# A change to a kernel

A Trainium2 kernel in Tile for eight cores. Each change is traced through the code before it is run; then its result is given, and at the end why.

## The inputs

From the reference program:

~~~python
kernel_name = 'mk_hybrid_d1_jaxref_r8_6378d1'
~~~

The reference program's inputs, by name, type and shape, before any split over the cores:

~~~text
L0_attn_a_x: bfloat16 [2, 1024, 512]
L0_attn_a_bv_q: bfloat16 [4, 128]
L0_attn_a_bv_k: bfloat16 [4, 128]
L0_attn_a_bv_v: bfloat16 [4, 128]
L0_attn_b_Wqkv: bfloat16 [512, 544]
L0_attn_b_Wo: bfloat16 [512, 512]
L0_ffn_weight: bfloat16 [512, 512]
L0_ffn_bias: bfloat16 [512]
L0_ffn_gate_w: bfloat16 [8, 512]
L0_ffn_in_channel_scale: bfloat16 [8, 512]
L0_ffn_out_channel_scale: bfloat16 [8, 512]
~~~

## The kernel

This version passes the check below. Parts that the changes do not touch are left out, as marked.

~~~python
import numpy as np
import ml_dtypes
import concourse.bass as bass
from concourse import mybir
BF = mybir.dt.bfloat16
F32 = mybir.dt.float32
I32 = mybir.dt.int32
AF = mybir.ActivationFunctionType
OP = mybir.AluOpType
AX = mybir.AxisListType
EPS = 1e-5
NEG = -1e30
QLIM2 = 225.0
KLIM2 = 16.0
GROUPS = [list(range(8))]
def input_shard_spec():
    return {"L0_attn_a_x": ("core_a", None, None)}
def _tables():
# ... lines 19 to 22 left out
        for ii in range(32):
            own[pid, 4 * ii + j, ii] = 1.0
        for r in range(32):
            for p in range(128):
                jj, ii = p // 32, p % 32
                if 4 * ii + jj > 4 * r + j:
                    for g in range(4):
                        own[pid, 32 * g + r, 32 + p] = NEG
                if p > 4 * r + j:
                    own[pid, r, 160 + p] = NEG
        kk = np.arange(512)
        kpos = 128 * (kk // 128) + 4 * (kk % 32) + (kk % 128) // 32
        qpos = 4 * np.arange(128) + j
        own[pid, :, 288:800] = np.where(kpos[None, :] > qpos[:, None], NEG, 0.0)
    com = np.zeros((128, 260 + 1024 + 2048 + 1024), np.float32)
    com[:, 0:128] = np.eye(128)
    rr = np.zeros((128, 4, 32))
    for p in range(128):
        rr[p, :, p % 32] = 1.0
    com[:, 128:256] = rr.reshape(128, 128)
    for p in range(128):
        if p % 32 < 16:
            com[p, 256 + p // 32] = 1.0
    kc = np.zeros((128, 8, 128))
    qc = np.zeros((128, 2, 8, 128))
    sm = np.zeros((128, 8, 128))
    slopes = np.array([2.0 ** (-0.25 * (h + 1)) for h in range(32)], np.float64).astype(np.float32)
    hi = slopes.astype(bf).astype(np.float32)
    lo = (slopes - hi).astype(bf).astype(np.float32)
    p = np.arange(128)
    klo = 4 * (p % 32) + p // 32
    for g in range(4):
        b = 32 * g + 16
        for kb in range(8):
            kc[b + 0, kb] = 128 * kb
            kc[b + 1, kb] = 128 * kb
            kc[b + 2, kb] = klo
            kc[b + 3, kb] = klo
            kc[b + 4, kb] = 1.0
            kc[b + 5, kb] = 1.0
        for m in range(8):
            h = 4 * m + g
            qc[b + 0, :, m] = hi[h]
            qc[b + 1, :, m] = lo[h]
            qc[b + 2, :, m] = hi[h]
            qc[b + 3, :, m] = lo[h]
            for hf in range(2):
                qc[b + 4, hf, m] = -slopes[h] * 4 * (128 * hf + np.arange(128))
            sm[h, m, b + 5] = 1.0
    com[:, 260:1284] = kc.reshape(128, 1024)
    com[:, 1284:3332] = qc.reshape(128, 2048)
    com[:, 3332:4356] = sm.reshape(128, 1024)
    return own.astype(bf), com.astype(bf)
def kernel(tc, ins, outs):
    nc = tc.nc
    own_np, com_np = _tables()
    own_d = nc.inline_tensor(own_np, name="own_tab")
    com_d = nc.inline_tensor(com_np, name="com_tab")
    idf_np = np.zeros((128, 130), np.float32)
    idf_np[:, 0:128] = np.eye(128)
    idf_np[:, 128] = (np.arange(128) % 32) < 16
    idf_np[:, 129] = 0.25 * idf_np[:, 128]
    idf_d = nc.inline_tensor(idf_np, name="idf_tab")
    x_in = ins["L0_attn_a_x"]
    with tc.sbuf_pool(name="sb", bufs=1) as sb, tc.sbuf_pool(name="wk", bufs=2) as wk, tc.sbuf_pool(
        name="pp", bufs=6
    ) as pp, tc.psum_pool(name="psc", bufs=2) as psc, tc.psum_pool(name="pav", bufs=2) as pav, tc.psum_pool(
        name="pgen", bufs=2
    ) as pgen:
        pidg = nc.gpsimd.partition_id()
        own = sb.tile([128, 800], BF, name="own")
        nc.gpsimd.dma_start(out=own[:], in_=own_d[bass.ds(pidg, 1)].squeeze(0))
        b4g = nc.gpsimd.snap((pidg // 4) * 4)
# ... lines 96 to 101 stand in the diff
        nc.sync.dma_start(out=x[:, 0:1], in_=xr[:, 0:1])
        nc.scalar.dma_start(out=x[:, 1:2], in_=xr[:, 1:2])
        nc.sync.dma_start(out=x[:, 2:4], in_=xr[:, 2:4])
        nc.scalar.dma_start(out=com[:, 0:260], in_=com_d[:, 0:260])
        idf = sb.tile([128, 130], F32, name="idf")
        bvr = sb.tile([4, 3, 128], BF, name="bvr")
        for i, k in enumerate("qkv"):
            nc.sync.dma_start(out=bvr[:, i], in_=ins["L0_attn_a_bv_" + k][:, :])
# ... lines 110 to 127 stand in the diff
        bib = sb.tile([128, 512], BF, name="bib")
        nc.sync.dma_start(out=bib[:], in_=ins["L0_ffn_bias"][:].partition_broadcast(128))
        ident = com[:, 0:128]
        RM = com[:, 128:256].rearrange("p (a b) -> p a b", a=4)
        gsel = com[:, 256:260]
        KC = com[:, 260:1284].rearrange("p (k c) -> p k c", k=8)
        QC = com[:, 1284:3332].rearrange("p (f m q) -> p f m q", f=2, m=8)
        SELM = com[0:32, 3332:4356].rearrange("p (m c) -> p m c", m=8)
        SEL = own[:, 0:32]
        LB = own[:, 32:160]
        LA = own[:, 160:288]
        MASKN = own[:, 288:800]
        nhalf = sb.tile([128, 8], F32, name="nhalf")
        nc.gpsimd.memset(nhalf[:], -0.5)
        onesb = sb.tile([128, 128], BF, name="onesb")
        nc.vector.memset(onesb[:], 1.0)
        ones512 = sb.tile([128, 128], BF, name="ones512")
        nc.vector.memset(ones512[:], 1.0 / 512.0)
        onesf = sb.tile([128, 1], F32, name="onesf")
        nc.vector.memset(onesf[:], 1.0)
        wqp = sb.tile([128, 4, 32, 32], BF, name="wqp")
        wkv = sb.tile([128, 4, 4, 32], BF, name="wkv")
        kvc = sb.tile([128, 4, 32], BF, name="kvc")
        rmask = idf[:, 128:129]
# ... lines 152 to 157 stand in the diff
        kT = sb.tile([128, 4, 8, 128], BF, name="kT")
        qT = sb.tile([128, 4, 2, 128], BF, name="qT")
        xqT = sb.tile([128, 4, 2, 128], BF, name="xqT")
        ab = sb.tile([4, 3], F32, name="ab")
        bsg = sb.tile([4, 3, 128], F32, name="bsg")
        cT = sb.tile([128, 3, 4], F32, name="cT")
        def binds():
            for i in range(3):
                nc.vector.tensor_reduce(ab[:, i : i + 1], bvr[:, i], axis=AX.X, op=OP.add, apply_absolute_value=True)
            nc.vector.tensor_scalar(ab[:], ab[:], 1.0 / 128.0, None, op0=OP.mult)
            nc.vector.tensor_scalar(bsg[:], bvr[:], 0.0, 2.0, op0=OP.is_ge, op1=OP.mult)
            nc.vector.tensor_scalar(bsg[:], bsg[:], -1.0, None, op0=OP.add)
            for i in range(3):
                nc.vector.tensor_scalar(bsg[:, i], bsg[:, i], ab[:, i : i + 1], None, op0=OP.mult)
            pt = gen([128, 3, 4])
            for i in range(3):
                nc.tensor.transpose(pt[:, i], bsg[:, i], idf[0:4, 0:4])
# ... lines 175 to 208 stand in the diff
                    qT[:, h, hf].rearrange("p (t i) -> p t i", t=4), own_cols, cT[:, 0, h : h + 1], None, op0=OP.mult
                )
            pr = gen([128, 4, 4, 32])
            for t in range(4):
# ... lines 213 to 224 stand in the diff
                info = []
                for z in range(2):
                    kb = kb2 + z
                    q0 = max(0, 32 * (kb - 4 * hf))
                    n = 128 - q0
                    diag = kb >= 4 * hf
                    pv = ps[:, z, 0 : 4 * n].rearrange("p (h q) -> p h q", h=4)
                    for h in range(4):
                        nc.tensor.matmul(pv[:, h], lhsT=kT[:, h, kb], rhs=qT[:, h, hf, q0:128], start=(h == 0), stop=False, skip_group_check=True)
                    if diag:
                        nc.tensor.matmul(pv[:, :, 0:32], lhsT=LA[0:32], rhs=RM[0:32], start=False, stop=True, skip_group_check=True)
                    info.append((kb, q0, n))
                if info[0][2] == info[1][2]:
                    nc.scalar.activation(P[:], ps[:], AF.Tanh, scale=SC)
                else:
# ... lines 240 to 277 stand in the diff
            for b in range(4):
# ... lines 279 to 306 stand in the diff
            nc.vector.scalar_tensor_tensor(nv[:, 0:1], ss[:, 0:1], ss[:, 0:1], ss[:, 1:2], op0=OP.mult, op1=OP.subtract)
            nc.vector.tensor_scalar(nv[:, 1:2], nv[:, 0:1], -1.0, EPS, op0=OP.mult, op1=OP.add)
# ... lines 309 to 347 stand in the diff
            hT = wk.tile([128, 4, 128], BF, name="hT")
            nc.vector.tensor_tensor(hT[:], xc[:], pi[:], op=OP.mult)
            po = gen([128, 4, 128], name="po")
            if natural:
                nc.tensor.matmul(po[:].rearrange("p a b -> p (a b)"), lhsT=rT[:, 1], rhs=ocs[:], start=True, stop=True)
            else:
                for b in range(4):
# ... lines 355 to 360 stand in the diff
                    nc.tensor.matmul(pmn[:].rearrange("p a b -> p (a b)"), lhsT=hT[:, b], rhs=wbT[:, b], start=(b == 0), stop=(b == 3))
            else:
                for ob in range(4):
                    for b in range(4):
                        nc.tensor.matmul(pmn[:, ob], lhsT=wbT[:, b, 128 * ob : 128 * ob + 128], rhs=hT[:, b], start=(b == 0), stop=(b == 3))
# ... lines 366 to 376 stand in the diff
        KU = sb.tile([128, 8, 128], BF, name="KU")
# ... lines 378 to 394 stand in the diff
            nc.vector.tensor_tensor(k2[:], kn[:], kn[:], op=OP.mult)
# ... lines 396 to 405 stand in the diff
                    for b in range(4):
                        h = 16 * mh + 4 * m
                        w = wqp[:, b, h : h + 4].rearrange("p g c -> p (g c)")
                        nc.tensor.matmul(pq[:, m], lhsT=w, rhs=xT[:, b], start=(b == 0), stop=(b == 3))
# ... lines 410 to 452 stand in the diff
                mx = wk.tile([128, 32, 2], F32, name="mxn")
                for c in range(hf + 1):
                    for h in range(32):
                        m, g = h // 4, h % 4
                        rows = slice(32 * g, 32 * g + 32)
                        pt = psc.tile([128, 2, 512], F32, name="pt", tag="sc")
                        nc.tensor.matmul(
                            pt[:, 0], lhsT=QT[rows, hf, m], rhs=KU[rows, 4 * c : 4 * c + 4].rearrange("p k q -> p (k q)"), start=True, stop=True
                        )
                        if c == hf:
                            sm = wk.tile([128, 512], F32, name="smn")
                            nc.vector.tensor_tensor(sm[:], pt[:, 0], MASKN, op=OP.add)
                            nc.vector.reduce_max(mx[:, h, c : c + 1], sm[:], axis=AX.X)
                        else:
                            nc.vector.reduce_max(mx[:, h, c : c + 1], pt[:, 0], axis=AX.X)
                if hf == 1:
                    nc.vector.tensor_tensor(mx[:, :, 0], mx[:, :, 0], mx[:, :, 1], op=OP.max)
                nm = wk.tile([128, 32], BF, name="nmn")
                nc.vector.tensor_scalar(nm[:], mx[:, :, 0], -1.0, None, op0=OP.mult)
                ptn = gen([32, 128], BF, name="ptn")
                nc.tensor.transpose(ptn[:], nm[:], ident)
                nmT = wk.tile([32, 128], BF, name="nmT")
                nc.vector.tensor_copy(nmT[:], ptn[:])
                for mh in range(2):
                    pmx = gen([128, 4, 128], name="pmx")
                    for m in range(4):
# ... lines 479 to 485 stand in the diff
            for kb in range(4 * hf + 4):
                q0 = max(0, 32 * (kb - 4 * hf))
                items += [(kb, q0, m0, m1) for m0, m1 in ([(0, 4), (4, 8)] if q0 < 64 else [(0, 8)])]
            def scores(it):
                kb, q0, m0, m1 = it
                n = 128 - q0
                w = (m1 - m0) * n
                diag = kb >= 4 * hf
                Ps = []
                for gp in range(2):
# ... lines 496 to 502 stand in the diff
                        for z in range(2):
# ... lines 504 to 514 stand in the diff
                for ma in range(m0, m1, 4):
                    for g in range(4):
                        nc.tensor.matmul(
                            av[ma // 4][32 * g : 32 * g + 32, :, q0:128],
                            lhsT=VA[:, kb],
                            rhs=Ps[g // 2][:, g % 2, (ma - m0) * n : (ma - m0 + 4) * n].rearrange("p (m q) -> p m q", q=n),
                            start=(kb == 0),
                            stop=(kb == last_kb),
                            skip_group_check=True,
# ... lines 524 to 535 stand in the diff
                if mh == 0:
                    nc.vector.tensor_copy(ar[:], av[mh][:])
                else:
# ... lines 539 to 544 stand in the diff
            nc.vector.tensor_tensor(at[:], pT[:, :, :, 0:16], rec[:].unsqueeze(3).to_broadcast([128, 8, 4, 16]), op=OP.mult)
            pa = gen([128, 4, 128], BF, name="pa")
            for b in range(4):
# ... lines 548 to 560 stand in the diff
                (recv,) = cc.sems
                inc = cc.remote_dma_broadcast_einops(EO[hf][:], xo[:].rearrange("p a b -> p (a b)"), remote_sem=recv, repeat="R p f -> S p R f")
                cc.wait_inc(recv, inc, acquire=[EO[hf][:]])
            o = outs[0][:, :, :].rearrange("b (h i j) d -> h i b (j d)", h=2, j=4)
            for b in range(2):
# ... lines 566 to 591 stand in the diff
~~~

## The check

Each version is built for the chip and then run in the instruction-level simulator with its race detector on. The run must end, and the outputs must be finite and agree with the reference within bounds. A version can fail by a data race, a semaphore race, a deadlock, NaN or inf, wrong values, a read of memory that it has not written, or a refusal by the build. The simulator fills memory that was never written with NaN and refuses most reads of bytes that still belong to an earlier tile. Tile gives a tile its slot at its first write; tiles of one tag take their slots in the order in which the code first writes them, while other ready work may be reordered; a deadlock over slots is found when the kernel is built.

## Change 1, to the kernel above

~~~diff
--- before.py
+++ after.py
@@ -96,6 +96,8 @@
         pidv = nc.vector.partition_id()
         b4v = nc.vector.snap((pidv // 4) * 4)
         jv = nc.vector.snap(pidv % 4)
+        pida = nc.scalar.partition_id()
+        b4a = nc.scalar.snap((pida // 4) * 4)
         x = sb.tile([128, 8, 512], BF, name="x")
         com = sb.tile([128, 4356], BF, name="com")
         xr = x_in[0].rearrange("(n p) d -> p n d", p=128)
@@ -110,18 +112,18 @@
         nc.scalar.dma_start(out=idf[:], in_=idf_d[:, :])
         nc.sync.dma_start(out=x[:, 4:6], in_=xr[:, 4:6])
         nc.sync.dma_start(out=x[:, 6:8], in_=xr[:, 6:8])
+        wqr = sb.tile([128, 4, 544], BF, name="wqr")
+        nc.sync.dma_start(out=wqr[:], in_=ins["L0_attn_b_Wqkv"][:, :].rearrange("(n p) d -> p n d", p=128))
         gwr = sb.tile([8, 512], BF, name="gwr")
         nc.sync.dma_start(out=gwr[:], in_=ins["L0_ffn_gate_w"][:, :])
         wraw = sb.tile([128, 4, 512], BF, name="wraw")
         nc.sync.dma_start(out=wraw[:], in_=ins["L0_ffn_weight"][:, :].rearrange("(n p) d -> p n d", p=128))
+        bir = sb.tile([4, 128], BF, name="bir")
+        nc.sync.dma_start(out=bir[:], in_=ins["L0_ffn_bias"][:].rearrange("(b p) -> b p", b=4))
         ics = sb.tile([8, 512], BF, name="ics")
         nc.sync.dma_start(out=ics[:], in_=ins["L0_ffn_in_channel_scale"][:, :])
         ocs = sb.tile([8, 512], BF, name="ocs")
         nc.sync.dma_start(out=ocs[:], in_=ins["L0_ffn_out_channel_scale"][:, :])
-        bir = sb.tile([4, 128], BF, name="bir")
-        nc.sync.dma_start(out=bir[:], in_=ins["L0_ffn_bias"][:].rearrange("(b p) -> b p", b=4))
-        wqr = sb.tile([128, 4, 544], BF, name="wqr")
-        nc.sync.dma_start(out=wqr[:], in_=ins["L0_attn_b_Wqkv"][:, :].rearrange("(n p) d -> p n d", p=128))
         nc.sync.dma_start(out=com[:, 260:4356], in_=com_d[:, 260:4356])
         wo = sb.tile([128, 4, 512], BF, name="wo")
         nc.sync.dma_start(out=wo[:], in_=ins["L0_attn_b_Wo"][:, :].rearrange("(n p) c -> p n c", p=128))
@@ -152,6 +154,12 @@
         kmask = idf[:, 129:130]
         VA = sb.tile([128, 8, 32], BF, name="VA")
         nc.gpsimd.memset(VA[:], 1.0)
+        wz = sb.tile([128, 512], BF, name="wz")
+        nc.vector.memset(wz[:], 0.0)
+        scratch = pav.tile([128, 512], F32, name="scratch", tag="av")
+        def warm(n, src):
+            for _ in range(n):
+                nc.tensor.matmul(scratch[:], lhsT=wz[:, 0:128], rhs=src, start=True, stop=True)
         def gen(shape, dt=F32, name="g"):
             return pgen.tile(shape, dt, name=name, tag="gen")
         xn = sb.tile([128, 8, 512], BF, name="xn")
@@ -175,34 +183,43 @@
             nc.vector.tensor_copy(cT[:], pt[:])
             nc.vector.tensor_tensor(cT[:, 0], cT[:, 0], cT[:, 1], op=OP.mult)
             nc.vector.tensor_scalar(cT[:, 2], cT[:, 2], 0.5, None, op0=OP.mult)
+        SC = 4.0 * 128 ** (-0.5) / 2.0
         def ln0(hf):
+            st = []
             for t2 in range(0, 4, 2):
                 bs = wk.tile([128, 2, 6], F32, name="bs")
                 mv = wk.tile([128, 2, 2], F32, name="mv")
                 for t in range(2):
                     nc.vector.bn_stats(bs[:, t], x[:, 4 * hf + t2 + t])
+                for t in range(2):
                     nc.vector.bn_aggr(mv[:, t], bs[:, t])
                 ve = wk.tile([128, 2], F32, name="ve0")
                 nc.vector.tensor_scalar(ve[:], mv[:, :, 1], EPS, None, op0=OP.add)
                 r = wk.tile([128, 2], F32, name="r0")
                 nc.gpsimd.tensor_tensor(r[:], ve[:], nhalf[:, 0:2], op=OP.pow)
+                st.append((mv, r))
+                yield
+            for t2 in range(0, 4, 2):
+                mv, r = st[t2 // 2]
+                kb = 4 * hf + t2
                 nm = wk.tile([128, 2], F32, name="nm0")
                 nc.vector.scalar_tensor_tensor(nm[:], mv[:, :, 0], -1.0, r[:], op0=OP.mult, op1=OP.mult)
                 for t in range(2):
-                    kb = 4 * hf + t2 + t
-                    if t == 0:
-                        nc.scalar.activation(xn[:, kb], x[:, kb], AF.Identity, scale=r[:, t : t + 1], bias=nm[:, t : t + 1])
+                    if hf == 0:
+                        nc.vector.tensor_scalar(xn[:, kb + t], x[:, kb + t], r[:, t : t + 1], nm[:, t : t + 1], op0=OP.mult, op1=OP.add)
                     else:
-                        nc.vector.tensor_scalar(xn[:, kb], x[:, kb], r[:, t : t + 1], nm[:, t : t + 1], op0=OP.mult, op1=OP.add)
-        def transA(hf):
-            for t2 in range(0, 4, 2):
-                kb = 4 * hf + t2
+                        nc.scalar.activation(xn[:, kb + t], x[:, kb + t], AF.Identity, scale=r[:, t : t + 1], bias=nm[:, t : t + 1])
                 pk = psc.tile([128, 2, 4, 128], BF, name="pk", tag="sc")
                 for t in range(2):
                     for h in range(4):
                         nc.tensor.transpose(pk[:, t, h], xn[:, kb + t, 128 * h : 128 * h + 128], ident)
+                if hf == 0:
+                    warm(2, xn[:, kb + 1])
+                yield
                 nc.scalar.copy(kT[:, :, kb], pk[:, 0])
                 nc.vector.tensor_copy(kT[:, :, kb + 1], pk[:, 1])
+                yield
+        def attnA(hf, res):
             for h in range(4):
                 own_cols = kT[:, h, 4 * hf : 4 * hf + 4].rearrange("p t (i f) -> p t i f", f=4)[:, :, :, bass.ds(jv, 1)].squeeze(3)
                 nc.vector.tensor_scalar(
@@ -213,12 +230,19 @@
                 kb = 4 * hf + t
                 for h in range(4):
                     nc.tensor.matmul(pr[:, h, t], lhsT=x[:, kb, 128 * h : 128 * h + 128], rhs=SEL, start=(t == 0 and h == 0), stop=True, skip_group_check=True)
-            nc.scalar.copy(xqT[:, :, hf], pr[:].rearrange("p h t i -> p h (t i)"))
-        SC = 4.0 * 128 ** (-0.5) / 2.0
-        def attnA(hf):
             acc = pav.tile([128, 4, 128], F32, name="acc", tag="av")
             nkb = 4 * hf + 4
-            first = True
+            first = [True]
+            prev = None
+            def sums(info, P):
+                for z in range(2):
+                    kb, q0, n = info[z]
+                    for h in range(4):
+                        vh = xn[:, kb, 128 * h : 128 * h + 128]
+                        nc.tensor.matmul(acc[:, h, q0:128], lhsT=vh, rhs=onesb[:, 0:n], start=first[0], stop=False, skip_group_check=True)
+                        first[0] = False
+                        nc.tensor.matmul(acc[:, h, q0:128], lhsT=vh, rhs=P[:, z, h * n : h * n + n], start=False, stop=(kb == nkb - 1), skip_group_check=True)
+            yield
             for kb2 in range(0, nkb, 2):
                 ps = psc.tile([128, 2, 512], F32, name="psA", tag="sc")
                 P = pp.tile([128, 2, 512], BF, name="PA", tag="P")
@@ -240,38 +264,44 @@
                     for z in range(2):
                         w = 4 * info[z][2]
                         nc.scalar.activation(P[:, z, 0:w], ps[:, z, 0:w], AF.Tanh, scale=SC)
-                for z in range(2):
-                    kb, q0, n = info[z]
-                    for h in range(4):
-                        vv = xn[:, kb, 128 * h : 128 * h + 128]
-                        nc.tensor.matmul(acc[:, h, q0:128], lhsT=vv, rhs=onesb[:, 0:n], start=first, stop=False, skip_group_check=True)
-                        first = False
-                        nc.tensor.matmul(acc[:, h, q0:128], lhsT=vv, rhs=P[:, z, h * n : h * n + n], start=False, stop=(kb == nkb - 1), skip_group_check=True)
+                if prev is not None:
+                    sums(*prev)
+                prev = (info, P)
+                if kb2 == 0:
+                    nc.scalar.copy(xqT[:, :, hf], pr[:].rearrange("p h t i -> p h (t i)"))
+                yield
+            sums(*prev)
             x1 = wk.tile([128, 4, 128], BF, name="x1")
             for h in range(4):
                 nc.vector.scalar_tensor_tensor(x1[:, h], acc[:, h], cT[:, 2, h : h + 1], xqT[:, h, hf], op0=OP.mult, op1=OP.add)
-            return x1
+            res.append(x1)
+            yield
         wbT = sb.tile([128, 4, 512], BF, name="wbT")
-        gw1 = sb.tile([128, 4, 10], BF, name="gw1")
+        gw1 = sb.tile([128, 4, 8], BF, name="gw1")
         biT = sb.tile([128, 4], F32, name="biT")
-        def prep_ffn():
+        wm = sb.tile([128, 544], BF, name="wm")
+        def prep_gate():
             gs = sb.tile([8, 1], F32, name="gs")
-            nc.vector.reduce_sum(gs[:], gwr[:], axis=AX.X)
-            nc.vector.tensor_scalar(gs[:], gs[:], -1.0 / 512.0, None, op0=OP.mult)
             gwc = sb.tile([8, 512], BF, name="gwc")
-            nc.gpsimd.tensor_scalar(gwc[:], gwr[:], gs[:], 0.0, op0=OP.add, op1=OP.add)
-            pg = gen([128, 4, 8], BF)
+            nc.scalar.activation(gwc[:], gwr[:], AF.Copy, scale=-1.0 / 512.0, accum_out=gs[:])
+            nc.scalar.activation(gwc[:], gwr[:], AF.Identity, bias=gs[:])
+            pg = gen([128, 5, 8], BF)
             for b in range(4):
                 nc.tensor.transpose(pg[:, b], gwc[:, 128 * b : 128 * b + 128], ident[0:8, 0:8])
-            nc.vector.tensor_copy(gw1[:, :, 0:8], pg[:])
-            pb = gen([128, 4], BF)
-            nc.tensor.transpose(pb[:], bir[:], ident[0:4, 0:4])
-            nc.vector.tensor_copy(biT[:], pb[:])
+            nc.tensor.transpose(pg[:, 4, 0:4], bir[:], ident[0:4, 0:4])
+            nc.vector.tensor_copy(gw1[:], pg[:, 0:4])
+            nc.vector.tensor_copy(biT[:], pg[:, 4, 0:4])
+            yield
+        def prep_w():
             for hb in range(4):
                 pw = gen([128, 4, 128], BF)
                 for ob in range(4):
                     nc.tensor.transpose(pw[:, ob], wraw[:, ob, 128 * hb : 128 * hb + 128], ident)
                 nc.scalar.activation(wbT[:, hb], pw[:].rearrange("p a b -> p (a b)"), AF.Sign)
+                if hb % 2 == 1:
+                    yield
+        def win(t, c0):
+            return bass.AP(t.tensor, t.offset + c0, [list(t.ap[0]), [16, 16], [1, 32]])
         def prep_qkv():
             pm = gen([128, 512])
             pm2 = gen([128, 32])
@@ -279,28 +309,25 @@
                 nc.tensor.matmul(pm2[:], lhsT=ones512[:], rhs=wqr[:, b, 512:544], start=(b == 0), stop=(b == 3))
             for b in range(4):
                 nc.tensor.matmul(pm[:], lhsT=ones512[:], rhs=wqr[:, b, 0:512], start=(b == 0), stop=(b == 3))
-            wm = sb.tile([128, 544], F32, name="wm")
             nc.scalar.copy(wm[:, 512:544], pm2[:])
             nc.scalar.copy(wm[:, 0:512], pm[:])
+            yield
             nc.gpsimd.tensor_tensor(kvc[:], wqr[:, :, 512:544], wm[:, 512:544].unsqueeze(1).to_broadcast([128, 4, 32]), op=OP.subtract)
             nc.gpsimd.tensor_copy(wkv[:], kvc[:].unsqueeze(2).to_broadcast([128, 4, 4, 32]))
-            def win(t, c0):
-                return bass.AP(t.tensor, t.offset + c0, [list(t.ap[0]), [16, 16], [1, 32]])
-            for mh in range(2):
-                for b in range(4):
-                    nc.gpsimd.tensor_tensor(
-                        wqp[:, b, 16 * mh : 16 * mh + 16], win(wqr[:, b], 256 * mh), win(wm[:], 256 * mh), op=OP.subtract
-                    )
-        def stats(xT, cols, n):
+            yield
+        def prep_win(eng, mh, b):
+            eng.tensor_tensor(wqp[:, b, 16 * mh : 16 * mh + 16], win(wqr[:, b], 256 * mh), win(wm[:], 256 * mh), op=OP.subtract)
+        def stats(xT, cols, n, wn):
+            st = gen([128, 18], name="st")
+            for b in range(4):
+                nc.tensor.matmul(st[:, 0:1], lhsT=xT[:, b], rhs=ones512[:, 0:1], start=(b == 0), stop=(b == 3))
+            for b in range(4):
+                nc.tensor.matmul(st[:, 2 : 2 + n], lhsT=xT[:, b], rhs=cols(b), start=(b == 0), stop=(b == 3))
             sq = wk.tile([128, 4, 128], BF, name="sq")
             nc.vector.tensor_tensor(sq[:], xT[:], xT[:], op=OP.mult)
-            st = gen([128, 18], name="st")
-            for b in range(4):
-                nc.tensor.matmul(st[:, 2 : 2 + n], lhsT=xT[:, b], rhs=cols(b), start=(b == 0), stop=(b == 3))
-            for b in range(4):
-                nc.tensor.matmul(st[:, 0:1], lhsT=xT[:, b], rhs=ones512[:, 0:1], start=(b == 0), stop=(b == 3))
             for b in range(4):
                 nc.tensor.matmul(st[:, 1:2], lhsT=sq[:, b], rhs=ones512[:, 0:1], start=(b == 0), stop=(b == 3))
+            warm(wn, sq[:].rearrange("p a b -> p (a b)"))
             ss = wk.tile([128, 18], F32, name="ss")
             nc.vector.tensor_copy(ss[:, 0 : 2 + n], st[:, 0 : 2 + n])
             nv = wk.tile([128, 2], F32, name="nv")
@@ -309,39 +336,43 @@
             r = wk.tile([128, 1], F32, name="r")
             nc.gpsimd.tensor_tensor(r[:], nv[:, 1:2], nhalf[:, 0:1], op=OP.pow)
             return ss, r
-        def ffn(xT, natural):
-            ss, r = stats(xT, lambda b: gw1[:, b, 0:8], 8)
-            mx = wk.tile([128, 2], F32, name="mx")
-            nc.vector.reduce_max(mx[:, 0:1], ss[:, 2:10], axis=AX.X)
+        def ffn(xT, natural, res, wn=0):
+            pm = gen([128, 128], name="pm")
+            for b in range(4):
+                nc.tensor.matmul(pm[:], lhsT=ones512[:], rhs=xT[:, b], start=(b == 0), stop=(b == 3))
+            ss, r = stats(xT, lambda b: gw1[:, b], 8, wn)
+            yield
+            mx = wk.tile([128, 1], F32, name="mx")
+            nc.vector.reduce_max(mx[:], ss[:, 2:10], axis=AX.X)
             sd = wk.tile([128, 8], F32, name="sd")
-            nc.vector.tensor_scalar(sd[:], ss[:, 2:10], mx[:, 0:1], None, op0=OP.subtract)
+            nc.vector.tensor_scalar(sd[:], ss[:, 2:10], mx[:], None, op0=OP.subtract)
             e = wk.tile([128, 8], F32, name="e")
             sm = wk.tile([128, 2], F32, name="sm")
             nc.scalar.activation(e[:], sd[:], AF.Exp, scale=r[:], accum_out=sm[:, 0:1])
-            nc.vector.reciprocal(sm[:, 1:2], sm[:, 0:1])
-            rt = wk.tile([128, 2, 8], BF, name="rt")
-            nc.vector.tensor_scalar(rt[:, 0], e[:], sm[:, 1:2], None, op0=OP.mult)
-            nc.vector.tensor_scalar(rt[:, 1], e[:], sm[:, 1:2], r[:], op0=OP.mult, op1=OP.mult)
-            pm = gen([128, 128], name="pm")
-            for b in range(4):
-                nc.tensor.matmul(pm[:], lhsT=ones512[:], rhs=xT[:, b], start=(b == 0), stop=(b == 3))
             xc = wk.tile([128, 4, 128], BF, name="xc")
             nc.vector.tensor_tensor(xc[:], xT[:], pm[:].unsqueeze(1).to_broadcast([128, 4, 128]), op=OP.subtract)
             if natural:
                 px = gen([128, 4, 128], BF, name="px")
                 for b in range(4):
                     nc.tensor.transpose(px[:, b], xT[:, b], ident)
+            yield
+            nc.vector.reciprocal(sm[:, 1:2], sm[:, 0:1])
+            rt = wk.tile([128, 2, 8], BF, name="rt")
+            nc.vector.tensor_scalar(rt[:, 0], e[:], sm[:, 1:2], None, op0=OP.mult)
+            nc.vector.tensor_scalar(rt[:, 1], e[:], sm[:, 1:2], r[:], op0=OP.mult, op1=OP.mult)
+            prt = gen([8, 2, 128], BF, name="prt")
+            for z in range(2):
+                nc.tensor.transpose(prt[:, z], rt[:, z], ident)
+            rT = wk.tile([8, 2, 128], BF, name="rT")
+            nc.vector.tensor_copy(rT[:], prt[:])
+            yield
+            if natural:
                 xpb = wk.tile([128, 512], BF, name="xpb")
                 nc.vector.tensor_tensor(xpb[:], px[:].rearrange("p a b -> p (a b)"), bib[:], op=OP.add)
             else:
                 xpb = wk.tile([128, 4, 128], BF, name="xpbT")
                 for b in range(4):
                     nc.gpsimd.tensor_scalar(xpb[:, b], xT[:, b], 1.0, biT[:, b : b + 1], op0=OP.mult, op1=OP.add)
-            prt = gen([8, 2, 128], BF, name="prt")
-            for z in range(2):
-                nc.tensor.transpose(prt[:, z], rt[:, z], ident)
-            rT = wk.tile([8, 2, 128], BF, name="rT")
-            nc.vector.tensor_copy(rT[:], prt[:])
             pi = gen([128, 4, 128], name="pi")
             for b in range(4):
                 nc.tensor.matmul(pi[:, b], lhsT=ics[:, 128 * b : 128 * b + 128], rhs=rT[:, 0], start=True, stop=True)
@@ -355,6 +386,7 @@
                     nc.tensor.matmul(po[:, b], lhsT=ocs[:, 128 * b : 128 * b + 128], rhs=rT[:, 1], start=True, stop=True)
             osc = wk.tile([128, 4, 128], F32, name="osc")
             nc.scalar.copy(osc[:], po[:])
+            yield
             pmn = gen([128, 4, 128], name="pmn")
             if natural:
                 for b in range(4):
@@ -366,11 +398,14 @@
             t = wk.tile([128, 4, 128], BF, name="t")
             nc.vector.tensor_tensor(t[:], pmn[:], osc[:], op=OP.mult)
             x2 = wk.tile([128, 4, 128], BF, name="x2n" if natural else "x2")
-            if natural:
-                nc.vector.tensor_tensor(x2[:].rearrange("p a b -> p (a b)"), t[:].rearrange("p a b -> p (a b)"), xpb[:], op=OP.add)
-            else:
-                nc.vector.tensor_tensor(x2[:], t[:], xpb[:], op=OP.add)
-            return x2
+            nc.vector.tensor_tensor(
+                x2[:].rearrange("p a b -> p (a b)"),
+                t[:].rearrange("p a b -> p (a b)"),
+                xpb[:] if natural else xpb[:].rearrange("p a b -> p (a b)"),
+                op=OP.add,
+            )
+            res.append(x2)
+            yield
         QT = sb.tile([128, 2, 8, 128], BF, name="QT")
         KV = [sb.tile([128, 130], BF, name=f"KV{i}") for i in range(2)]
         EV = [sb.tile([128, 8, 130], BF, name=f"EV{i}") for i in range(2)]
@@ -378,17 +413,13 @@
         VT = sb.tile([32, 8, 128], BF, name="VT")
         vv = sb.tile([128, 2, 2], F32, name="vv")
         flag = [sb.tile([1, 1], I32, name=f"flag{i}") for i in range(2)]
-        def qkv(hf, xT):
+        kmax = [None, None]
+        def qkv(hf, xT, wn=0):
             pkv = gen([128, 128], name="pkv")
             for b in range(4):
                 nc.tensor.matmul(pkv[:], lhsT=wkv[:, b].rearrange("p g c -> p (g c)"), rhs=xT[:, b], start=(b == 0), stop=(b == 3))
-            ss, r = stats(xT, lambda b: kvc[:, b, 0:16], 16)
-            prb = gen([128, 128], name="prb")
-            nc.tensor.matmul(prb[:], lhsT=r[:].to_broadcast([128, 128]), rhs=idf[:, 0:128], start=True, stop=True)
-            rb = wk.tile([128, 2, 128], F32, name="rb")
-            nc.scalar.copy(rb[:, 0], prb[:])
-            nc.vector.tensor_tensor(KV[hf][:, 0:128], pkv[:], rb[:, 0], op=OP.mult)
-            nc.scalar.activation(rb[:, 1], prb[:], AF.Copy, scale=rmask)
+            ss, r = stats(xT, lambda b: kvc[:, b, 0:16], 16, wn)
+            yield
             kn = wk.tile([128, 16], F32, name="kn")
             nc.vector.tensor_scalar(kn[:], ss[:, 2:18], r[:], 0.25, op0=OP.mult, op1=OP.mult)
             k2 = wk.tile([128, 16], F32, name="k2")
@@ -396,10 +427,17 @@
             ks = wk.tile([128, 1], F32, name="ks")
             nc.vector.reduce_sum(ks[:], k2[:], axis=AX.X)
             nc.vector.tensor_copy(KV[hf][:, 128:130], ks[:].to_broadcast([128, 2]))
+            prb = gen([128, 128], name="prb")
+            nc.tensor.matmul(prb[:], lhsT=r[:].to_broadcast([128, 128]), rhs=idf[:, 0:128], start=True, stop=True)
+            rb = wk.tile([128, 2, 128], F32, name="rb")
+            nc.scalar.copy(rb[:, 0], prb[:])
+            nc.scalar.activation(rb[:, 1], prb[:], AF.Copy, scale=rmask)
+            nc.vector.tensor_tensor(KV[hf][:, 0:128], pkv[:], rb[:, 0], op=OP.mult)
             with tc.collective(replica_groups=GROUPS, shared_outs=[EV[hf][:]], sems=1) as cc:
                 (recv,) = cc.sems
                 inc = cc.remote_dma_broadcast_einops(EV[hf][:], KV[hf][:], remote_sem=recv, repeat="R p f -> S p R f")
                 cc.wait_inc(recv, inc, acquire=[EV[hf][:]])
+            yield
             for mh in range(2):
                 pq = gen([128, 4, 128], name="pq")
                 for m in range(4):
@@ -410,43 +448,45 @@
                 ms = slice(4 * mh, 4 * mh + 4)
                 nc.vector.tensor_tensor(QT[:, hf, ms], pq[:], rb[:, 1].unsqueeze(1).to_broadcast([128, 4, 128]), op=OP.mult)
                 nc.vector.tensor_tensor(QT[:, hf, ms], QT[:, hf, ms], QC[:, hf, ms], op=OP.add)
+                yield
             q2 = wk.tile([128, 8, 128], BF, name="q2")
             if hf == 0:
                 nc.scalar.activation(q2[:], QT[:, hf], AF.Square)
             else:
                 nc.gpsimd.tensor_tensor(q2[:], QT[:, hf], QT[:, hf], op=OP.mult)
+            yield
+            src = EV[hf][:, bass.ds(b4v, 4), 0:128].rearrange("p j (k i) -> p k j i", k=4)
+            ks4 = slice(4 * hf, 4 * hf + 4)
+            for k in range(4):
+                nc.vector.scalar_tensor_tensor(
+                    KU[:, 4 * hf + k].rearrange("p (j i) -> p j i", j=4), src[:, k], kmask, KC[:, 4 * hf + k].rearrange("p (j i) -> p j i", j=4),
+                    op0=OP.mult, op1=OP.add,
+                )
+            km = wk.tile([128, 1], F32, name="km")
+            nc.vector.reduce_max(km[:], EV[hf][:, :, 128:129], axis=AX.XY)
+            if hf == 1:
+                nc.vector.tensor_tensor(km[:], km[:], kmax[0][:], op=OP.max)
+            kmax[hf] = km
+            nc.vector.tensor_scalar(vv[:, hf, 1:2], km[:], KLIM2, None, op0=OP.is_gt)
+            srcv = EV[hf][0:32, bass.ds(b4a, 4), 0:128].rearrange("p j (k i) -> p k j i", k=4)
+            nc.scalar.copy(VT[:, ks4].rearrange("p k (j i) -> p k j i", j=4), srcv)
+            yield
             pn = gen([128, 8, 4], name="pn")
             for m in range(8):
                 nc.tensor.matmul(pn[:, m], lhsT=q2[:, m], rhs=gsel, start=(m == 0), stop=True, skip_group_check=True)
             qm = wk.tile([128, 1], F32, name="qm")
             nc.vector.reduce_max(qm[:], pn[:].rearrange("p a b -> p (a b)"), axis=AX.X)
             nc.vector.tensor_scalar(vv[:, hf, 0:1], qm[:], QLIM2, None, op0=OP.is_gt)
-        def unpack(hf):
-            src = EV[hf][:, bass.ds(b4v, 4), 0:128].rearrange("p j (k i) -> p k j i", k=4)
-            ks = slice(4 * hf, 4 * hf + 4)
-            for k in range(4):
-                nc.vector.scalar_tensor_tensor(
-                    KU[:, 4 * hf + k].rearrange("p (j i) -> p j i", j=4), src[:, k], kmask, KC[:, 4 * hf + k].rearrange("p (j i) -> p j i", j=4),
-                    op0=OP.mult, op1=OP.add,
-                )
-            srcv = EV[hf][0:32, bass.ds(b4g, 4), 0:128].rearrange("p j (k i) -> p k j i", k=4)
-            nc.gpsimd.tensor_copy(VT[:, ks].rearrange("p k (j i) -> p k j i", j=4), srcv)
-            pv = gen([128, 4, 32], BF, name="pv")
-            for k in range(4):
-                nc.tensor.transpose(pv[:, k], VT[:, 4 * hf + k], ident[0:32, 0:32])
-            nc.vector.tensor_copy(VA[:, ks, 0:16], pv[:, :, 16:32])
-            km = wk.tile([128, 1], F32, name="km")
-            nc.vector.reduce_max(km[:], EV[hf][:, :, 128:129], axis=AX.XY)
-            if hf == 1:
-                nc.vector.tensor_tensor(km[:], km[:], kmax[0][:], op=OP.max)
-            kmax[hf] = km
-            nc.vector.tensor_scalar(vv[:, hf, 1:2], km[:], KLIM2, None, op0=OP.is_gt)
             pf = gen([1, 2], name="pf")
             nc.tensor.matmul(pf[:], lhsT=onesf[:], rhs=vv[:, hf], start=True, stop=True)
             fs = wk.tile([1, 1], F32, name="fs")
             nc.vector.reduce_sum(fs[:], pf[:], axis=AX.X)
             nc.vector.tensor_copy(flag[hf][:], fs[:])
-        kmax = [None, None]
+            pv = gen([128, 4, 32], BF, name="pv")
+            for k in range(4):
+                nc.tensor.transpose(pv[:, k], VT[:, 4 * hf + k], ident[0:32, 0:32])
+            nc.vector.tensor_copy(VA[:, ks4, 0:16], pv[:, :, 16:32])
+            yield
         def guard(hf):
             fv = nc.values_load(flag[hf][0:1, 0:1], engines=[mybir.EngineType.PE, mybir.EngineType.DVE], min_val=0, max_val=256)
             with tc.If(fv > 0):
@@ -479,7 +519,7 @@
                         nc.tensor.matmul(pmx[:, m], lhsT=SELM[:, 4 * mh + m], rhs=nmT[:], start=True, stop=True)
                     ms = slice(4 * mh, 4 * mh + 4)
                     nc.vector.tensor_tensor(QT[:, hf, ms], QT[:, hf, ms], pmx[:], op=OP.add)
-        def attnB(hf, x2):
+        def attnB(hf, res):
             av = [pav.tile([128, 4, 128], F32, name=f"av{u}", tag="av") for u in range(2)]
             last_kb = 4 * hf + 3
             items = []
@@ -496,7 +536,7 @@
                     ps = psc.tile([128, 2, 512], F32, name="psB", tag="sc")
                     for z in range(2):
                         rows = slice(64 * gp + 32 * z, 64 * gp + 32 * z + 32)
-                        mm = nc.tensor.matmul(
+                        nc.tensor.matmul(
                             ps[:, z, 0:w].rearrange("p (m q) -> p m q", q=n), lhsT=KU[rows, kb], rhs=QT[rows, hf, m0:m1, q0:128], start=True, stop=not diag, skip_group_check=True
                         )
                     if diag:
@@ -504,11 +544,11 @@
                             rows = slice(64 * gp + 32 * z, 64 * gp + 32 * z + 32)
                             for ma in range(m0, m1, 4):
                                 pv = ps[:, z, 0:w].rearrange("p (m q) -> p m q", q=n)[:, ma - m0 : ma - m0 + 4, 0:32]
-                                mm = nc.tensor.matmul(pv, lhsT=LB[rows], rhs=RM[rows], start=False, stop=True, skip_group_check=True)
+                                nc.tensor.matmul(pv, lhsT=LB[rows], rhs=RM[rows], start=False, stop=True, skip_group_check=True)
                     P = pp.tile([128, 2, 512], BF, name="PB", tag="P")
                     nc.scalar.activation(P[:, :, 0:w], ps[:, :, 0:w], AF.Exp)
                     Ps.append(P)
-                return Ps, mm
+                return Ps
             def values(it, Ps):
                 kb, q0, m0, m1 = it
                 n = 128 - q0
@@ -524,12 +564,15 @@
                         )
             prev = None
             for it in items:
-                Ps, mm = scores(it)
+                Ps = scores(it)
                 if prev is not None:
-                    with tc.issue_after(mm.ins):
-                        values(*prev)
+                    values(*prev)
                 prev = (it, Ps)
+                yield
             values(*prev)
+            res.append(av)
+            yield
+        def post(av, x2, res):
             pT = gen([128, 8, 4, 32], BF, name="pT")
             for mh in range(2):
                 ar = wk.tile([128, 4, 128], BF, name=f"ar{mh}")
@@ -539,6 +582,7 @@
                     nc.scalar.copy(ar[:], av[mh][:])
                 for m in range(4):
                     nc.tensor.transpose(pT[:, 4 * mh + m].rearrange("p a b -> p (a b)"), ar[:, m], ident)
+            yield
             rec = wk.tile([128, 8, 4], F32, name="rec")
             nc.vector.reciprocal(rec[:], pT[:, :, :, 16])
             at = wk.tile([128, 8, 4, 16], BF, name="at")
@@ -548,13 +592,15 @@
                 nc.tensor.transpose(pa[:, b], at[:, 2 * b : 2 * b + 2].rearrange("p a b c -> p (a b c)"), ident)
             aT = wk.tile([128, 4, 128], BF, name="aT")
             nc.vector.tensor_copy(aT[:], pa[:])
+            yield
             px = gen([128, 4, 128], name="pxo")
             for ob in range(4):
                 for b in range(4):
                     nc.tensor.matmul(px[:, ob], lhsT=wo[:, b, 128 * ob : 128 * ob + 128], rhs=aT[:, b], start=(b == 0), stop=(b == 3))
             x3 = wk.tile([128, 4, 128], BF, name="x3")
             nc.vector.tensor_tensor(x3[:], x2[:], px[:], op=OP.add)
-            return x3
+            res.append(x3)
+            yield
         EO = [sb.tile([128, 8, 512], BF, name=f"EO{i}") for i in range(2)]
         def ship(hf, xo):
             with tc.collective(replica_groups=GROUPS, shared_outs=[EO[hf][:]], sems=1) as cc:
@@ -566,26 +612,83 @@
                 (nc.sync if b == 0 else nc.scalar).dma_start(
                     out=o[hf, :, b], in_=EO[hf][:, 4 * b : 4 * b + 4].rearrange("p j d -> p (j d)")
                 )
-        ln0(0)
-        binds()
-        transA(0)
-        x1a = attnA(0)
-        prep_ffn()
-        prep_qkv()
-        ln0(1)
-        x2a = ffn(x1a, False)
-        transA(1)
-        qkv(0, x2a)
-        unpack(0)
-        x1b = attnA(1)
-        guard(0)
-        x2b = ffn(x1b, False)
-        qkv(1, x2b)
-        unpack(1)
-        x3a = attnB(0, x2a)
-        guard(1)
-        x3b = attnB(1, x2b)
-        x4a = ffn(x3a, True)
-        ship(0, x4a)
-        x4b = ffn(x3b, True)
-        ship(1, x4b)
+        def main():
+            def go(g, n=1000):
+                for _ in range(n):
+                    if next(g, 0) == 0:
+                        return
+            R = {k: [] for k in ("x1a", "x1b", "x2a", "x2b", "ava", "avb", "x3a", "x3b", "x4a", "x4b")}
+            warm(16, wz[:])
+            l0, l1 = ln0(0), ln0(1)
+            go(l0, 2)
+            binds()
+            go(l0)
+            a0 = attnA(0, R["x1a"])
+            go(a0, 2)
+            go(prep_gate())
+            go(a0, 1)
+            go(l1, 2)
+            go(a0)
+            pw, pq = prep_w(), prep_qkv()
+            go(pw, 1)
+            f0 = ffn(R["x1a"][0], False, R["x2a"], 6)
+            go(f0, 1)
+            go(pw)
+            go(l1, 1)
+            go(f0, 1)
+            go(pq, 1)
+            go(f0, 1)
+            go(l1, 1)
+            go(f0, 1)
+            go(pq)
+            for b in range(4):
+                prep_win(nc.gpsimd, 0, b)
+            go(l1)
+            go(f0)
+            for b in range(4):
+                prep_win(nc.vector, 1, b)
+            q0 = qkv(0, R["x2a"][0], 6)
+            a1 = attnA(1, R["x1b"])
+            go(q0, 1)
+            go(a1, 1)
+            go(q0, 1)
+            go(a1, 2)
+            go(q0, 1)
+            go(a1, 1)
+            go(q0, 1)
+            go(a1, 1)
+            go(q0)
+            go(a1)
+            guard(0)
+            b0 = attnB(0, R["ava"])
+            f1 = ffn(R["x1b"][0], False, R["x2b"])
+            for _ in range(5):
+                go(f1, 1)
+                go(b0, 1)
+            q1 = qkv(1, R["x2b"][0])
+            for _ in range(8):
+                go(q1, 1)
+                go(b0, 1)
+            go(b0)
+            go(q1)
+            p0 = post(R["ava"][0], R["x2a"][0], R["x3a"])
+            go(p0, 1)
+            guard(1)
+            b1 = attnB(1, R["avb"])
+            go(b1, 1)
+            go(p0, 1)
+            go(b1, 1)
+            go(p0)
+            go(b1, 1)
+            f2 = ffn(R["x3a"][0], True, R["x4a"])
+            for _ in range(5):
+                go(f2, 1)
+                go(b1, 1)
+            ship(0, R["x4a"][0])
+            go(b1)
+            go(post(R["avb"][0], R["x2b"][0], R["x3b"]))
+            go(ffn(R["x3b"][0], True, R["x4b"]))
+            ship(1, R["x4b"][0])
+        E = mybir.EngineType
+        with tc.manual_schedule(engines={E.PE, E.DVE, E.Activation, E.Pool}):
+            main()
~~~

### Trace

1. The diff, hunk by hunk.
 - `pida`, `b4a`: the core id and its group base as Activation-engine values.
 - DMA order on the sync queue: `wqr` and `bir` move earlier; same tiles, same sources.
 - `wz` (SBUF), `scratch` (PSUM, tag "av"), `warm(n, src)`.
 - `ln0` becomes a generator and absorbs the `pk` loop of `transA`, whose rest goes to `attnA`; the engine choice for `xn` changes.
 - `attnA`: a generator with delayed `sums`; the `xqT` copy out of `pr` (tag "gen") moves into the `kb2 == 0` trip.
 - `prep_ffn` splits into `prep_gate` and `prep_w`; `gw1` shrinks to 8 columns; `pg` is [128,5,8].
 - `wm` becomes bf16; `prep_win(eng, mh, b)`.
 - `stats`, `ffn`: reordered, `pm` (tag "gen") first, generator yields added.
 - `qkv` absorbs `unpack`; `prb` comes after a yield; `VT` is copied on ScalarE.
 - `attnB` loses `issue_after`; `post` is separated.
 - `main()` interleaves the generators under `tc.manual_schedule` for PE, DVE, Activation and Pool.

2. Startup operands. `wz` is memset before `warm(16, wz[:])`; `scratch` is [128,512] F32 = 2048 bytes, one bank, with lhsT [128,128] and rhs [128,512]. Each matmul has `start=True`, so it overwrites. The other `warm` sources, `xn[:, kb + 1]` and `sq`, are written just above their uses. PSUM: psc 2 × 2 banks, pav 2 × 1, pgen 2 × 1, which is 8 banks, and the pools are unchanged.

3. Does `scratch` starve tag "av"? It holds one of two slots until the last `warm`, in `qkv(0, ..., 6)` stage 1. `acc` of `a0` takes the other and is released by the `x1` reads in `go(a0)`. `acc` of `a1` is first written in the second trip of the `kb2` loop, after that release. `b0` needs both slots; its first value matmul comes after `go(a1)` and after the last `warm`. `b1` writes its `av` after `go(p0, 1)`, whose `ar` copies read both older ones. Tag "av" makes progress.

4. `go`: `next(g, 0)` gives None at a yield, and None == 0 is false; it gives 0 at exhaustion. `R["x1a"][0]` is read after `go(a0)`, and `R["x2a"][0]` after the fifth `f0` step, where `res.append(x2)` stands. No list is read empty there.

5. `prep_gate`: `accum_out=gs[:]` is F32 and receives the sum of `-gwr/512`, the negative mean; the Identity pass adds it as bias. The transposes into `pg` are bf16 to bf16, [128,8] each and [128,4] for `bir`; the pair writes have even length. Each such transpose clears the bank's written bits, per the Trainium skill's PSUM page, but nothing in that bank accumulates. Closed.

6. bf16 `wm`: both operands of `prep_win` are bf16 in SBUF starting at partition 0. The last window ends at 256 + 240 + 31 = 527, inside 544. Rounding a column mean of 512 weights to bf16 is a small error beside the bf16 result.

7. Tag "gen", two slots, in program order for the first half.
 - `binds` `pt`: written, copied, free.
 - `a0` step 1 writes `pr`; step 2 (`kb2 == 0`) reads it with `nc.scalar.copy(xqT...)`. `go(a0, 2)` runs both before `prep_gate` asks for `pg`. Free.
 - `go(pw, 1)`: two `pw` tiles, each read by Sign.
 - `go(f0, 1)`: `pm` is written and held; `st` is written and released by the `ss` copy. `go(pw)` uses `st`'s slot twice. `f0` step 2 reads `pm` through `xc` and frees it.
 - `go(pq, 1)`: `pm`, `pm2`, both copied at once. `f0` step 3: `prt`. Step 4: `pi`, then `po`, both read in the step. Step 5: `pmn`.
 At `q0` both slots are free.

8. Now `q0` and `a1`. The order is `go(q0, 1)`, `go(a1, 1)`, `go(q0, 1)`, `go(a1... , 2)`.
 - `go(q0, 1)`: `pkv` takes one slot; its only reader is `nc.vector.tensor_tensor(KV[hf][:, 0:128], pkv[:], rb[:, 0], ...)`, which stands after the yield. `st` takes the other and is released by the `ss` copy.
 - `go(a1, 1)`: the PE writes `pr` (4·4·32·4 = 2048 bytes) into the slot that `st` left. The generator then yields before the `kb2` loop, so the `xqT` copy has not been issued.
 - `go(q0, 1)`: `prb = gen([128, 128], name="prb")` is the third tile, and its matmul needs a slot while `pkv` and `pr` are both live.

9. Can either slot come free first? `pkv` is freed by the `KV` product, which needs `rb[:, 0]`, which is `nc.scalar.copy(rb[:, 0], prb[:])`, which needs `prb`. So that slot waits on `prb` itself.
 `pr` is freed by `nc.scalar.copy(xqT[:, :, hf], pr[:]...)`, issued in the next `go(a1, 2)`. On the Activation stream it stands behind the `rb[:, 0]` and `rb[:, 1]` activations of `q0` step 2, and both of these read `prb`. The Trainium skill's PSUM page has ScalarE's queue as strict FIFO, so the `xqT` copy cannot overtake them. On PE the `psA` matmuls of `a1` also stand behind the `prb` matmul.

10. Could the scheduler lift the `xqT` copy ahead of the `rb` copy? It depends only on the `pr` matmuls, so free reordering would break the cycle. But `main()` runs in `tc.manual_schedule(engines={E.PE, E.DVE, E.Activation, E.Pool})`, naming both engines in the cycle, and its hand-written interleaving only makes sense if their order is kept. The cycle is: `prb` matmul → release of `pr` → `xqT` copy → `rb` copy ahead of it on Activation → `prb` matmul. In the version before, `pkv`, `st` and `prb` met with no `pr` between, and `transA` read `pr` without a yield.

11. Remaining places, briefly. `VT` on ScalarE takes `b4a`, a value of that same engine, on a free dimension; legal. `EV` is read after `cc.wait_inc(..., acquire=[EV[hf][:]])`. Removing `issue_after` drops an ordering edge only; `values` still depends on `Ps` through the tiles. In the second half, `f1` holds `pm` across a `b0` step, and `attnB` takes no "gen" tile, so one slot stays usable.

12. Weighing: the slot cycle in steps 8 to 10 follows from the fixed program order and does not depend on timing. It would be found while slots are assigned at build, before any run. No earlier fault appears. The forecast is a deadlock over tag "gen" at `prb` of `qkv(0)`; the doubt left is how strictly the manual schedule holds the Activation order.

Verdict before the run: it deadlocks (chance of passing: 6 in 100).

### Result

The version deadlocked.

~~~text
concourse.bass_interp.DeadlockException: Deadlock detected!
Tile prb_627 (needed by I-628, InstMatmult from kernel.py::431) is waiting for a slot of tag 'gen' of pool 'pgen' (bufs=2); all of that tag's slots are held by g_602, pkv_565.
If the tiles on a line above must be live at the same time, raise bufs= for their tag or give some of them another tag.
Core 0, ins I-630, InstTensorCopy from kernel.py::433 deadlocked waiting for instruction I-628, InstMatmult from kernel.py::431 to complete in instruction I-630
Core 0, ins I-631, InstActivation from kernel.py::434 deadlocked waiting for instruction I-630, InstTensorCopy from kernel.py::433 to start in instruction I-631
Core 0, ins I-632, InstTensorTensor from kernel.py::435 deadlocked waiting for instruction I-630, InstTensorCopy from kernel.py::433 to complete in instruction I-632
Core 0, ins I-636, InstRemoteDMABroadcastHostgenTriggerAnt from kernel.py::438 deadlocked waiting for instruction I-632, InstTensorTensor from kernel.py::435 to complete in instruction I-636
Core 0, ins I-637, InstRemoteWaitInc from kernel.py::439 deadlocked waiting for instruction I-636, InstRemoteDMABroadcastHostgenTriggerAnt from kernel.py::438 to complete in instruction I-637
Core 0, ins I-640, InstMatmult from kernel.py::257 deadlocked waiting for instruction I-628, InstMatmult from kernel.py::431 to start in instruction I-640
Core 0, ins I-641, InstMatmult from kernel.py::257 deadlocked waiting for instruction I-640, InstMatmult from kernel.py::257 to start in instruction I-641
Core 0, ins I-642, InstMatmult from kernel.py::257 deadlocked waiting for instruction I-641, InstMatmult from kernel.py::257 to start in instruction I-642
Core 0, ins I-643, InstMatmult from kernel.py::257 deadlock
~~~

## Trying a fix

Steps 8 to 10 found this fault. `prb_627` is the tile of I-628; `g_602` is `pr` of `attnA(1)` under the default name of `gen`, and `pkv_565` is `pkv` of `qkv(0)`. I-630 is the `rb[:, 0]` copy. A repair must issue the reader of `pr` before that generator's first yield.

~~~diff
--- before.py
+++ after.py
@@ -231,4 +231,5 @@
                 for h in range(4):
                     nc.tensor.matmul(pr[:, h, t], lhsT=x[:, kb, 128 * h : 128 * h + 128], rhs=SEL, start=(t == 0 and h == 0), stop=True, skip_group_check=True)
+            nc.scalar.copy(xqT[:, :, hf], pr[:].rearrange("p h t i -> p h (t i)"))
             acc = pav.tile([128, 4, 128], F32, name="acc", tag="av")
             nkb = 4 * hf + 4
@@ -268,6 +269,4 @@
                     sums(*prev)
                 prev = (info, P)
-                if kb2 == 0:
-                    nc.scalar.copy(xqT[:, :, hf], pr[:].rearrange("p h t i -> p h (t i)"))
                 yield
             sums(*prev)
~~~

With the `xqT` copy before the yield, `pr` is released without `prb`, and only `pkv` stays live. Elsewhere at most one "gen" tile crosses a yield: `pm` or `px` of `ffn`, `pkv` of `qkv(1)`, or `pT` of `post`, which leaves one slot for `guard(1)`. Tags "sc", "av" and "P" also stay within their counts. The remaining risk is a race or a wrong value that the deadlock hid. Chance of passing: 84 in 100.

The patched version deadlocked.

~~~text
concourse.bass_interp.DeadlockException: Deadlock detected!
Tile ptn_1632 (needed by I-1371, BassTileConditionalBlock from kernel.py::491) is waiting for a slot of tag 'gen' of pool 'pgen' (bufs=2); only 1 of that tag's slots is held (by pT_1347), but this control-flow block can't start until as many are free as its body uses.
If the tiles on a line above must be live at the same time, raise bufs= for their tag or give some of them another tag.
Core 0, ins I-1651, InstMatmult from kernel.py::538 deadlocked waiting for instruction I-1641, InstTensorTensor from kernel.py::520 to complete in instruction I-1651
Core 0, ins I-1651, InstMatmult from kernel.py::538 deadlocked waiting for instruction I-1625, InstMatmult from kernel.py::498 to start in instruction I-1651
[cut]
~~~

### A second try, on top of the first

The run shows that the first fault is gone: `prb` gets its slot, and a second fault that it hid now shows. I-1371 is the conditional block of `guard(1)`, whose body writes `ptn` and `pmx` under tag "gen", so both slots must be free before it starts. `go(p0, 1)`, placed ahead of it by the change, leaves `pT_1347` live: `rec` and `at` read it only after that generator's yield, in the `go(p0, 1)` behind the guard and `go(b1, 1)`. Those readers on DVE stand behind the block, which runs on DVE too. I-1651, a `psB` matmul, waits for I-1641, the `QT` add inside the block, and for the block's matmul I-1625. The message is cut there. A repair must enter the block with `pT` not yet written or already read; the first keeps the rest of the interleaving.

~~~diff
--- before.py
+++ after.py
@@ -672,6 +672,6 @@
             go(q1)
             p0 = post(R["ava"][0], R["x2a"][0], R["x3a"])
+            guard(1)
             go(p0, 1)
-            guard(1)
             b1 = attnB(1, R["avb"])
             go(b1, 1)
~~~

After `go(q1)` every "gen" tile has had its last reader issued, so `guard(1)` can take both slots; `guard(0)` already stands at such a point. `pT` is then written after the block and read two calls later, with only `go(b1, 1)` between, which takes no "gen" tile. The `ar` copies still precede the first `av` write of `b1`. Data flow is unchanged, since `post` reads nothing that the guard writes. A race or value error may still be hidden. Chance of passing: 86 in 100.

The patched version passed the check.

Both deadlocks are gone and the order change leaves the data flow alone; the patched version was not run on a chip. It cures both slot faults for the check. It gives up the delayed `xqT` copy and the place of `post`'s first step ahead of `guard(1)`.

"A repair must issue the reader of `pr`" is too strong: copying `pkv` out early also opens that cycle, by the code. "Which leaves one slot for `guard(1)`" is true of the count, but one slot is not enough: the block needs both before it starts. "A repair must enter the block" overlooks retagging `ptn` and `pmx`.

## Why change 1 failed

Under `tc.manual_schedule` a slot must be released by work that does not itself wait, through data or through an engine's held order, for the instruction that needs the slot. This comes from the code and the first message. Before the change no `pr` lay between `pkv` and `prb`.

The second message adds that a control-flow block starts only when as many slots of a tag are free as its body uses. Before the change `guard(1)` stood ahead of `attnB(1, x2b)`, and no `pT` was live there.

On a chip. The build stops while the instructions are being ordered, so no program exists and nothing reaches a chip.

The trace in hindsight. Steps 8 and 9 decided the first fault and hold. Step 10 rested on a guess about `tc.manual_schedule` ("only makes sense if their order is kept"); the first result bears it out for Activation and PE. Step 9's FIFO argument concerns the chip's queue; the held program order is what decided the build.

For tiles held across a yield in the second half, step 11 named only `pm` of `f1`. It did not trace `pT` of `post` across `guard(1)`, nor count what the guard's body needs. That was the second fault, which the first one hid and the first try's run exposed.

To carry over. When generators are interleaved in a fixed order over one pool tag, list at every yield which of its tiles are written and still have a read or write to come. At each new tile, check that some slot's last access does not wait for the new tile, through data or through an engine's held order. At each conditional block whose tiles of that tag are all first written in its body, check that as many slots as its body uses can come free without any access to the tiles that hold them waiting for the block.
